# A change to a kernel

A Trainium2 kernel in Tile for eight cores. Each change is traced through the code before it is run; then its result is given, and at the end why.

## The inputs

From the reference program:

~~~python
kernel_name = 'mk_conv_attn_hybrid_d2_conv_nchw256_r4_20bed1'
~~~

The reference program's inputs, by name, type and shape, before any split over the cores:

~~~text
x: bfloat16 [8, 64, 16, 16]
L0_conv_w_reduce: bfloat16 [16, 64]
L0_conv_b_reduce: bfloat16 [16]
L0_conv_w_span: bfloat16 [144, 16]
L0_conv_b_span: bfloat16 [144]
L1_attn_att_w: bfloat16 [192]
L1_attn_z_w: bfloat16 [64, 128]
L1_attn_z_b: bfloat16 [64]
L1_attn_r_w: bfloat16 [64, 128]
L1_attn_r_b: bfloat16 [64]
L1_attn_f_w: bfloat16 [64, 128]
L1_attn_f_b: bfloat16 [64]
L1_ffn_router_w: bfloat16 [8, 64]
L1_ffn_w1: bfloat16 [8, 682, 64]
L1_ffn_w2: bfloat16 [8, 64, 682]
L1_ffn_w3: bfloat16 [8, 682, 64]
~~~

## The kernel

This version passes the check below.

~~~python
import numpy as np
import ml_dtypes
import concourse.bass as bass
from concourse import mybir
BF = mybir.dt.bfloat16
F32 = mybir.dt.float32
U32 = mybir.dt.uint32
ACT = mybir.ActivationFunctionType
OP = mybir.AluOpType
AX = mybir.AxisListType
H = 682
ORDER = ((0, 1, 2, 3, 4, 5), (0, 2, 1, 5, 3, 4), (0, 2, 1, 5, 3, 4), (2, 0, 1, 3, 4, 5))
J = 11
ALL = ("core_a", "core_b", "hbm")
def input_shard_spec():
    return {
        "x": (ALL, None, None, None),
        "L1_ffn_w1": (ALL, None, None),
        "L1_ffn_w2": (ALL, None, None),
        "L1_ffn_w3": (ALL, None, None),
    }
def _consts():
    ident = np.eye(128, dtype=np.float32)
    grp = np.zeros((128, 64))
    for g in range(16):
        grp[g, 4 * g:4 * g + 4] = 1.0
    cb = np.concatenate([ident, grp], 1).astype(ml_dtypes.bfloat16)
    avg = np.zeros((128, 128), np.float32)
    for p in range(128):
        for q in range(128):
            if (p % 64) // 2 == (q % 64) // 2:
                avg[p, q] = 1.0 / 512.0
    iot = np.tile(np.arange(8, dtype=np.float32), (128, 1))
    cf = np.concatenate([avg, iot], 1).astype(np.float32)
    return cb, cf
def kernel(tc, ins, outs):
    nc = tc.nc
    V, S, P, T, SY = nc.vector, nc.scalar, nc.gpsimd, nc.tensor, nc.sync
    out = outs[0]
    cb_np, cf_np = _consts()
    cb_d = nc.inline_tensor(cb_np, name="constb")
    cf_d = nc.inline_tensor(cf_np, name="constf")
    with tc.tile_pool(name="sb", bufs=1) as sb, \
            tc.tile_pool(name="wk", bufs=2) as wk, \
            tc.tile_pool(name="ps", bufs=1, space=bass.MemoryType.PSUM) as ps, \
            tc.manual_schedule():
        def pst(tag, shape, dt=F32, name=None):
            return ps.tile(shape, dt, name=name, tag=tag, bufs={"A": 2, "B": 2, "C": 1, "D": 1, "E": 1, "F": 1}[tag])
        def warm(tile, n):
            for _ in range(n):
                T.matmul(tile[:], wz[:, 0:128], wz[:], start=True, stop=True)
        x = ins["x"]
        xo = sb.tile([128, 128], BF, name="xo")
        xh = sb.tile([128, 32], BF, name="xh")
        cf = sb.tile([128, 136], F32, name="cf")
        cb = sb.tile([128, 192], BF, name="cb")
        wr2 = sb.tile([49, 128], BF, name="wr2")
        wspb = sb.tile([16, 9, 17], BF, name="wspb")
        bsp = sb.tile([16, 9], BF, name="bsp")
        brr = sb.tile([1, 49], BF, name="brr")
        ones = sb.tile([1, 128], BF, name="ones")
        epsr = sb.tile([1, 3], F32, name="epsr")
        onesf = sb.tile([1, 128], F32, name="onesf")
        aw = sb.tile([11, 64], BF, name="aw")
        zrf = sb.tile([64, 3, 128], BF, name="zrf")
        brow = sb.tile([128, 192], BF, name="brow")
        wn = sb.tile([62, 2, 11, 64], BF, name="wn")
        w2n = sb.tile([64, 704], BF, name="w2n")
        mineW = sb.tile([128, 6, 3, 64], BF, name="mineW")
        everyW = sb.tile([128, 3, 8, 2, 3, 64], BF, name="everyW")
        gp = sb.tile([128, 10, 18], BF, name="gp")
        mhalf = sb.tile([128, 2], F32, name="mhalf")
        pwarm = sb.tile([128, 2], F32, name="pwarm")
        wz = sb.tile([128, 256], BF, name="wz")
        WR = sb.tile([128, 49], BF, name="WR")
        WS = sb.tile([49, 9, 128], BF, name="WS")
        S.preload_act_table(ACT.Exp)
        V.memset(wz[:], 0.0)
        V.memset(wr2[:], 0.0)
        V.memset(brr[:], 1.0)
        V.memset(w2n[:, H:704], 0.0)
        V.memset(mhalf[:], -0.5)
        V.memset(epsr[:], 0.0)
        V.memset(epsr[:, 1:2], 1e-5)
        V.memset(onesf[:], 1.0)
        V.memset(ones[:], 1.0)
        V.memset(WS[:], 0.0)
        V.memset(gp[:], 0.0)
        V.memset(mineW[:, 0:5, 0:2, 62:64], 0.0)
        V.memset(mineW[:, 5, :, :], 0.0)
        xt = x[0, :, :, :].tensor
        ws_src = ins["L0_conv_w_span"][:, :]
        with nc.allow_non_contiguous_dma(reason="small weights"):
            SY.dma_start(out=xo[:], in_=x.rearrange("o c (h r) w -> o h c (r w)", h=2)[0])
            SY.dma_start(out=cf[:], in_=cf_d[:, :])
            SY.dma_start(out=wspb[:, :, 0:16], in_=bass.AP(ws_src.tensor, 0, [[144, 16], [16, 9], [1, 16]]))
            SY.dma_start(out=cb[:], in_=cb_d[:, :])
            SY.dma_start(out=wr2[0:16, 0:64], in_=ins["L0_conv_w_reduce"][:, :])
            SY.dma_start(out=wr2[32:48, 64:128], in_=ins["L0_conv_w_reduce"][:, :])
            SY.dma_start(out=xh[:], in_=bass.AP(xt, 112, [[0, 2], [256, 64], [1, 32]]))
            SY.dma_start(out=wn[:, 0], in_=ins["L1_ffn_w1"].rearrange("o (j p) c -> (o p) j c", j=J))
            SY.dma_start(out=wn[:, 1], in_=ins["L1_ffn_w3"].rearrange("o (j p) c -> (o p) j c", j=J))
            for i, nme in enumerate(("z", "r", "f")):
                SY.dma_start(out=zrf[:, i, :], in_=ins[f"L1_attn_{nme}_w"][:, :])
            for i in range(2):
                SY.dma_start(out=w2n[32 * i:32 * i + 32, 0:H],
                             in_=bass.AP(ins["L1_ffn_w2"][:, :, :].tensor, 2 * H * i, [[4 * H, 16], [H, 2], [1, H]]))
            P.dma_start(out=bsp[:], in_=ins["L0_conv_b_span"].rearrange("(g k) -> g k", k=9))
            P.dma_start(out=brr[:, 0:16], in_=ins["L0_conv_b_reduce"].rearrange("(p o) -> p o", p=1))
            P.dma_start(out=aw[0:3, :], in_=ins["L1_attn_att_w"].rearrange("(t f) -> t f", t=3))
            P.dma_start(out=aw[3:11, :], in_=ins["L1_ffn_router_w"][:, :])
        P.memset(pwarm[:], 1.0)
        P.tensor_tensor(pwarm[:], pwarm[:], mhalf[:], OP.pow)
        ident = cb[:, 0:128]
        egrp = cb[0:16, 128:192]
        avg = cf[:, 0:128]
        iota8 = cf[:, 128:136]
        P.tensor_copy(wspb[:, :, 16], bsp[:])
        P.tensor_copy(brr[:, 32:48], brr[:, 0:16])
        gst = pst("B", [128, 3], F32, name="gst")
        s12 = sb.tile([128, 3], F32, name="s12")
        sq = sb.tile([128, 128], BF, name="sq")
        V.tensor_reduce(s12[:, 0:1], xo[:], AX.X, OP.add)
        V.tensor_scalar(s12[:, 2:3], s12[:, 0:1], -1.0, None, OP.mult)
        S.activation(sq[:], xo[:], ACT.Square, accum_out=s12[:, 1:2])
        T.matmul(gst[:], onesf[:], epsr[:], start=True, stop=False)
        T.matmul(gst[:], avg, s12[:], start=False, stop=True)
        nv = sb.tile([128, 1], F32, name="nv")
        rstd = sb.tile([128, 1], F32, name="rstd")
        V.tensor_scalar(nv[:], gst[:, 0:1], gst[:, 2:3], gst[:, 1:2], OP.mult, OP.add)
        P.tensor_tensor(rstd[:], nv[:], mhalf[:, 0:1], OP.pow)
        with nc.allow_non_contiguous_dma(reason="small weights"):
            for i in range(3):
                P.dma_start(out=brow[:, 64 * i:64 * i + 64],
                            in_=bass.AP(ins[f"L1_attn_{'zrf'[i]}_b"][:].tensor, 0, [[0, 128], [1, 64]]))
        wsps = (pst("A", [49, 5, 64], F32, name="wsp0"), pst("A", [49, 4, 64], F32, name="wsp1"))
        for i, (k0, k1) in enumerate(((0, 5), (5, 9))):
            for k in range(k0, k1):
                for o in (0, 32):
                    T.matmul(wsps[i][o:o + 17, k - k0, :], wspb[:, k, :], egrp, start=True, stop=True)
            for h in range(2):
                o = slice(32 * h, 32 * h + 17)
                S.copy(WS[o, k0:k1, 64 * h:64 * h + 64], wsps[i][o, :, :])
        wrp = pst("C", [128, 49], BF, name="wrp")
        T.transpose(wrp[:], wr2[:], ident[0:49, 0:49])
        hidp = pst("B", [49, 128], F32, name="hidp")
        T.matmul(hidp[:], brr[:], ones[:], start=True, stop=False)
        V.tensor_scalar(gp[:, 1:9, 1:17], xo[:].rearrange("p (r w) -> p r w", w=16), gst[:, 0:1],
                        rstd[:, 0:1], OP.subtract, OP.mult)
        V.tensor_copy(WR[:], wrp[:])
        V.tensor_scalar(gp[0:64, 9, 1:17], xh[0:64, 16:32], gst[0:64, 0:1], rstd[0:64, 0:1],
                        OP.subtract, OP.mult)
        V.tensor_scalar(gp[64:128, 0, 1:17], xh[64:128, 0:16], gst[64:128, 0:1], rstd[64:128, 0:1],
                        OP.subtract, OP.mult)
        T.matmul(hidp[:].rearrange("p (r w) -> p r w", w=16), WR[:], gp[:, 1:9, 1:17],
                 start=False, stop=True)
        hid = sb.tile([49, 128], BF, name="hid")
        V.tensor_scalar(hid[:], hidp[:], 0.0, None, OP.max)
        prod = sb.tile([128, 9, 128], BF, name="prod")
        kms = sb.tile([128, 2, 8, 16], BF, name="kms")
        tps = pst("D", [128, 2, 64], F32, name="tps")
        tpf = tps[:].rearrange("p h c -> p (h c)")
        T.matmul(tpf, xo[:], ident, start=True, stop=False)
        def win(k0, n):
            i, j = divmod(k0, 3)
            g0 = gp[:, i:i + 8, j:j + 16]
            step = 1 if j + n <= 3 else 16
            return bass.AP(g0.tensor, g0.offset, [list(g0.ap[0]), [step, n], [18, 8], [1, 16]])
        groups = ((0, 2, "A", V), (7, 2, "F", P), (3, 2, "A", V), (2, 1, "B", V), (5, 2, "C", V))
        kmt = {}
        for k0, n, tag, eng in groups:
            km = pst(tag, [128, n, 8, 16], F32, name=f"km{k0}")
            kmt[k0] = km
            for j in range(n):
                T.matmul(km[:, j].rearrange("p r w -> p (r w)"), WS[:, k0 + j, :], hid[:],
                         start=True, stop=True)
        S.copy(kms[:], kmt[7][:])
        for k0, n, tag, eng in groups:
            eng.tensor_tensor(prod[:, k0:k0 + n, :].rearrange("p k (r w) -> p k r w", w=16),
                              kms[:] if eng is P else kmt[k0][:], win(k0, n), OP.mult)
        order = (0, 1, 3, 4, 2, 7, 8, 5, 6)
        for k in order:
            T.matmul(tpf, prod[:, k, :], ident, start=False, stop=(k == order[-1]))
        wtp = pst("F", [64, 2, 3, 64], BF, name="wtp")
        for a in range(2):
            for i in range(3):
                T.transpose(wtp[:, a, i, :], zrf[:, i, 64 * a:64 * a + 64], ident[0:64, 0:64])
        WT = sb.tile([64, 2, 192], BF, name="WT")
        awp = pst("B", [64, 11], BF, name="awp")
        T.transpose(awp[:], aw[:], ident[0:11, 0:11])
        awT = sb.tile([64, 11], F32, name="awT")
        rwT = sb.tile([64, 8], BF, name="rwT")
        S.copy(awT[:], awp[:])
        S.copy(rwT[:], awp[:, 3:11])
        w13p = pst("B", [128, 11, 64], BF, name="w13p")
        for j in range(J):
            for s in range(2):
                T.transpose(w13p[64 * s:64 * s + 64, j, 0:62], wn[:, s, j, :], ident[0:62, 0:62])
        S.copy(mineW[:, 0:5, 0:2, 0:62], w13p[:, 0:10, 0:62].rearrange("p (u a) f -> p u a f", a=2))
        S.copy(mineW[:, 5, 0, 0:62], w13p[:, 10, 0:62])
        w2p = pst("E", [128, 6, 64], BF, name="w2p")
        for j in range(J + 1):
            o = 62 * min(j, J - 1)
            T.transpose(w2p[64 * (j % 2):64 * (j % 2) + 64, j // 2, :], w2n[:, o:o + 64], ident[0:64, 0:64])
        l = sb.tile([128, 2, 64], BF, name="l")
        TH = sb.tile([128, 2, 256], F32, name="TH")
        st1 = sb.tile([128, 2, 9], F32, name="st1")
        st2 = sb.tile([128, 2, 9], F32, name="st2")
        for st in (st1, st2):
            P.memset(st[:, :, 6:9], 0.0)
            P.memset(st[:, :, 8:9], 64e-5)
        mv1 = sb.tile([128, 2, 2], F32, name="mv1")
        rs1 = sb.tile([128, 2], F32, name="rs1")
        V.bn_stats(st1[:, 0, 0:6], tps[:, 0, :])
        V.bn_stats(st1[:, 1, 0:6], tps[:, 1, :])
        V.bn_aggr(mv1[:, 0, :], st1[:, 0, :])
        V.bn_aggr(mv1[:, 1, :], st1[:, 1, :])
        V.tensor_copy(WT[:, :, 0:64], wtp[:, :, 0, :])
        V.tensor_scalar(WT[:, :, 64:192], wtp[:, :, 1:3, :].rearrange("p c a b -> p c (a b)"), 0.5, None, OP.mult)
        for h in range(2):
            P.tensor_tensor(rs1[:, h:h + 1], mv1[:, h, 1:2], mhalf[:, 0:1], OP.pow)
        for h in range(2):
            V.tensor_scalar(l[:, h, :], tps[:, h, :], mv1[:, h, 0:1], rs1[:, h:h + 1],
                            OP.subtract, OP.mult)
            if h == 0:
                V.tensor_copy(mineW[:, 0:5, 2, :], w2p[:, 0:5, :])
                P.tensor_scalar(brow[:, 64:192], brow[:, 64:192], 0.5, None, OP.mult)
        catT = sb.tile([64, 256], BF, name="catT")
        qT = sb.tile([64, 256], BF, name="qT")
        for h in range(2):
            ltA = pst("A", [64, 128], BF, name="ltA")
            ltB = pst("B", [64, 128], BF, name="ltB")
            T.transpose(ltA[:], l[:, h, :], ident)
            T.transpose(ltB[:], l[:, h, :], ident)
            V.tensor_scalar(qT[:, 128 * h:128 * h + 128], ltA[:], awT[:, 2:3], awT[:, 1:2],
                            OP.mult, OP.add)
            S.copy(catT[:, 128 * h:128 * h + 128], ltB[:])
        nmx = sb.tile([128, 2], F32, name="nmx")
        sm = sb.tile([128, 2], F32, name="sm")
        rc = sb.tile([128, 2], F32, name="rc")
        Pm = sb.tile([128, 2, 256], BF, name="Pm")
        PT = sb.tile([128, 2, 2, 128], BF, name="PT")
        U = sb.tile([128, 2, 192], BF, name="U")
        gpre = sb.tile([128, 2, 192], F32, name="gpre")
        m2 = sb.tile([128, 2, 128], F32, name="m2")
        ms = sb.tile([128, 2, 64], F32, name="ms")
        t2 = sb.tile([128, 2, 64], F32, name="t2")
        def f_ug(h):
            for a, dst in enumerate((gs, us)):
                T.matmul(dst[:, h, :], catT[:, 128 * h:128 * h + 128], WT[:, a, :], start=True, stop=True)
        gs = pst("C", [128, 2, 192], F32, name="gs")
        us = pst("F", [128, 2, 192], F32, name="us")
        g1 = sb.tile([128, 2, 192], F32, name="g1")
        def f_g1(h):
            if h == 1:
                V.tensor_copy(U[:, h], us[:, h])
            V.tensor_tensor(g1[:, h], gs[:, h], brow[:], OP.add)
            if h == 0:
                S.copy(U[:, h], us[:, h])
        f_ug(0)
        f_g1(0)
        scs = []
        for it in range(2):
            scs.append(pst("AB"[it], [128, 256], F32, name="sc"))
            T.matmul(scs[it][:], qT[:, 128 * it:128 * it + 128], catT[:], start=True, stop=True)
        f_ug(1)
        S.copy(mineW[0:64, 5, 1, :], w2p[0:64, 5, :])
        S.copy(mineW[64:128, 5, 2, :], w2p[64:128, 5, :])
        P.tensor_copy(TH[:, :, 0:64], l[:])
        with tc.collective(replica_groups=[list(range(8))], shared_outs=[everyW[:]], sems=3) as cc:
            for g, recv in enumerate(cc.sems):
                cc.remote_dma_broadcast_einops(everyW[:, g], mineW[:, 2 * g:2 * g + 2], remote_sem=recv,
                                               repeat="R p u a f -> S p R u a f")
            for g, recv in enumerate(cc.sems):
                cc.wait_inc(recv, 16, acquire=[everyW[:, g]])
        for it in range(2):
            V.tensor_reduce(nmx[:, it:it + 1], scs[it][:], AX.X, OP.max, negate=True)
        f_g1(1)
        ptps = []
        for it in range(2):
            S.activation(Pm[:, it, :], scs[it][:], ACT.Exp, bias=nmx[:, it:it + 1],
                         accum_out=sm[:, it:it + 1])
            ptp = pst("AB"[it], [128, 2, 128], BF, name="ptp")
            for jt in range(2):
                T.transpose(ptp[:, jt, :], Pm[:, it, 128 * jt:128 * jt + 128], ident)
            V.tensor_copy(PT[:, it], ptp[:])
            V.reciprocal(rc[:, it:it + 1], sm[:, it:it + 1])
        for it in range(2):
            g2 = pst("AB"[it], [128, 192], F32, name="g2")
            for jt in range(2):
                T.matmul(g2[:], PT[:, it, jt, :], U[:, jt, :], start=(jt == 0), stop=(jt == 1))
            V.scalar_tensor_tensor(gpre[:, it, :], g2[:], rc[:, it:it + 1], g1[:, it, :], OP.mult, OP.add)
            S.activation(TH[:, it, 64:256], gpre[:, it, :], ACT.Tanh)
        S.preload_act_table(ACT.Silu)
        mv2 = sb.tile([128, 2, 2], F32, name="mv2")
        rs2 = sb.tile([128, 2], F32, name="rs2")
        n = sb.tile([128, 2, 64], BF, name="n")
        wt0 = pst("E", [128, 256], F32, name="wt0")
        warm(wt0, 14)
        def f_m2(h):
            V.scalar_tensor_tensor(m2[:, h, :], TH[:, h, 128:256], 1.0, TH[:, h, 0:128], OP.add, OP.mult)
        def f_ms(h):
            V.tensor_tensor(ms[:, h, :], m2[:, h, 0:64], m2[:, h, 64:128], OP.add)
        def f_t2(h):
            V.scalar_tensor_tensor(t2[:, h, :], ms[:, h, :], 0.5, tps[:, h, :], OP.mult, OP.add)
        def f_bn(h):
            V.bn_stats(st2[:, h, 0:6], t2[:, h, :])
        def f_ag(h):
            V.bn_aggr(mv2[:, h, :], st2[:, h, :])
            P.tensor_tensor(rs2[:, h:h + 1], mv2[:, h, 1:2], mhalf[:, 0:1], OP.pow)
        for f, h in ((f_m2, 0), (f_ms, 0), (f_m2, 1), (f_t2, 0), (f_ms, 1), (f_bn, 0), (f_ag, 0),
                     (f_t2, 1), (f_bn, 1), (f_ag, 1)):
            f(h)
        for h in range(2):
            V.tensor_scalar(n[:, h, :], t2[:, h, :], mv2[:, h, 0:1], rs2[:, h:h + 1],
                            OP.subtract, OP.mult)
        nT = sb.tile([128, 256], BF, name="nT")
        for h in range(2):
            ntp = pst("CF"[h], [128, 128], BF, name="ntp")
            for o in (0, 64):
                T.transpose(ntp[o:o + 64, :], n[:, h, :], ident)
            if h == 0:
                warm(wt0, 2)
            (V.tensor_copy if h == 1 else S.copy)(nT[:, 128 * h:128 * h + 128], ntp[:])
        res = sb.tile([128, 2, 64], F32, name="res")
        t2s = sb.tile([128, 2, 2, 64], BF, name="t2s")
        for h in range(2):
            P.tensor_copy(res[:, h].rearrange("p (i a q) -> p i a q", i=2, q=2),
                          t2[:, h].rearrange("p (a i q) -> p i a q", i=2, q=2))
        def emit_residual(ep):
            for o in range(2):
                P.tensor_tensor(res[:], res[:], ye[:, ep, :, o], OP.add)
            if ep == 1:
                P.tensor_copy(t2s[:, 0], res[:])
                P.tensor_tensor(t2s[:, 1], res[:], t2s[:, 0], OP.subtract)
        ye = sb.tile([128, 4, 2, 2, 64], BF, name="ye")
        chunks = []
        for ep in range(4):
            chunks += [(ep, d) for d in ORDER[ep]]
        NCH = len(chunks)
        hhs = {}
        ys = {}
        late = []
        mults = {}
        h1t = [pst(t, [128, 2, 256], F32, name="h1") for t in "AAE"]
        h3t = [pst(t, [128, 2, 256], F32, name="h3") for t in "BBDF"]
        def emit_h(c):
            ep, d = chunks[c]
            w = 2 if d < 5 else 1
            h1 = h1t[c % 3]
            h3 = h3t[c % 4 if c < 23 else 0]
            sl = wk.tile([128, 2, 256], BF, name="sl", bufs=NCH)
            hh = wk.tile([128, 2, 256], BF, name="hh", bufs=NCH)
            hhs[c] = hh
            toks = (slice(0, 128), slice(128, 256)) if c == 0 else (slice(0, 256),)
            banks = [(h1t[2], h3t[2]), (h1, h3)][-len(toks):]
            for tk, (h1, h3) in zip(toks, banks):
                for o in range(2):
                    e = 2 * ep + o
                    for s, hp in ((0, h1), (1, h3)):
                        r = slice(64 * s, 64 * s + 64)
                        if w == 2:
                            T.matmul(hp[:, o, tk], everyW[r, d // 2, e, d % 2, 0:2, :].rearrange("p a b -> p (a b)"),
                                     nT[r, tk], start=True, stop=True)
                        else:
                            T.matmul(hp[64 * o:64 * o + 64, 0, tk], everyW[r, 2, e, 1, 0, :], nT[r, tk],
                                     start=True, stop=True)
                S.activation(sl[:, 0:w, tk], h1[:, 0:w, tk], ACT.Silu)
            while late:
                late.pop()()
            def copy_and_multiply():
                h3s = wk.tile([128, 2, 256], BF, name="h3s", bufs=4)
                S.copy(h3s[:], h3[:])
                P.tensor_tensor(hh[:], sl[:], h3s[:], OP.mult)
            def multiply():
                for tk, (_, h3) in zip(toks, banks):
                    V.tensor_tensor(hh[:, 0:w, tk], sl[:, 0:w, tk], h3[:, 0:w, tk], OP.mult)
            if pooled(c):
                late.append(copy_and_multiply)
            else:
                mults[c] = multiply
        def pooled(c):
            return chunks[c][1] == 2 and chunks[c][0] > 0
        pend = list(range(NCH))
        counts = {}
        yys = {}
        stores = []
        def emit_ys(now, limit):
            for c in list(pend):
                if limit and c // 6 == pend[0] // 6 and now >= max(c + (6 if pooled(c) else 4), c // 6 * 6 + 6):
                    pend.remove(c)
                    emit_y(c)
                    limit -= 1
        def emit_y(c):
            ep, d = chunks[c]
            k = counts.get(ep, 0)
            counts[ep] = k + 1
            if k == 0:
                if ep < 3:
                    yy = pst("C", [128, 2, 2, 64], F32, name="y")
                    yys[ep] = yy
                    ys[ep] = (yy[:, 0], yy[:, 1])
                else:
                    ys[ep] = (pst("C", [128, 2, 64], F32, name="yl")[:],
                              h3t[3][:, 0, 0:128].rearrange("p (o f) -> p o f", o=2))
            y = ys[ep]
            hh = hhs[c]
            for h in range(2):
                for o in range(2):
                    e = 2 * ep + o
                    wsl = everyW[:, d // 2, e, d % 2, 2 if d < 5 else 1 + o, :]
                    T.matmul(y[h][:, o, :], hh[:, o if d < 5 else 0, 128 * h:128 * h + 128], wsl,
                             start=(k == 0 and (h == 0 or ep == 3) and o == 0), stop=(k == 5), skip_group_check=True)
            if k == 5 and ep < 3:
                stores.append(lambda: V.tensor_tensor(ye[:, ep], yys[ep][:], bc(gt[:, 0, 2 * ep:2 * ep + 1], [[8, 2], [1, 2], [0, 64]]), OP.mult))
        def emit_acc(eps, halves=(0, 1)):
            for h in halves:
                o_ = accs[h]
                for ep in eps:
                    for o in range(2):
                        T.matmul(o_, ye[:, ep, h, o, :], dgl[:, o, :] if (ep, h) == (3, 1) else ident,
                                 start=(ep == 2 and o == 0), stop=(ep == 3 and o == 1),
                                 skip_group_check=True)
                    if ep == 2:
                        for part in range(2):
                            T.matmul(o_, t2s[:, part, h, :], ident, start=False, stop=False,
                                     skip_group_check=True)
        vs = sb.tile([128, 2, 8], F32, name="vs")
        ix = sb.tile([128, 2, 8], U32, name="ix")
        ls = sb.tile([128, 2, 8], F32, name="ls")
        ixf = sb.tile([128, 2, 8], F32, name="ixf")
        dv = sb.tile([128, 2, 8], F32, name="dv")
        et = sb.tile([128, 2, 8], F32, name="et")
        e1 = sb.tile([128, 2, 8], F32, name="e1")
        e2 = sb.tile([128, 2, 8], F32, name="e2")
        ss = sb.tile([128, 2], F32, name="ss")
        den = sb.tile([128, 2], F32, name="den")
        gg = sb.tile([128, 2, 2], F32, name="gg")
        ga = sb.tile([128, 2, 8], F32, name="ga")
        gb = sb.tile([128, 2, 8], F32, name="gb")
        gt = sb.tile([128, 2, 8], F32, name="gt")
        eq = sb.tile([128, 2, 2, 8], F32, name="eq")
        def bc(ap, dims):
            return bass.AP(ap.tensor, ap.offset, [list(ap.ap[0])] + dims)
        def router_0():
            lg = pst("C", [128, 2, 8], F32, name="lg")
            for h in range(2):
                T.matmul(lg[:, h, :], nT[0:64, 128 * h:128 * h + 128], rwT[:], start=True, stop=True)
            S.copy(ls[:], lg[:])
        def router_1():
            for h in range(2):
                V.max(vs[:, h, :], ls[:, h, :])
            for h in range(2):
                V.max_index(ix[:, h, :], vs[:, h, :], ls[:, h, :])
            P.tensor_tensor(dv[:], vs[:], bc(vs[:], [[8, 2], [0, 8]]), OP.subtract)
            P.tensor_copy(ixf[:, :, 0:2], ix[:, :, 0:2])
        def router_2():
            S.activation(et[:], dv[:], ACT.Tanh, scale=0.5)
            P.tensor_scalar(e1[:], et[:], -1.0, 1.0, OP.mult, OP.add)
            P.tensor_scalar(e2[:], et[:], 1.0, None, OP.add)
            V.tensor_tensor(eq[:], bc(iota8, [[0, 2], [0, 2], [1, 8]]), bc(ixf[:], [[1, 2], [8, 2], [0, 8]]),
                            OP.is_equal)
        def router_3():
            V.reciprocal(e1[:], e1[:])
            P.tensor_tensor(e1[:], e1[:], e2[:], OP.mult)
        def router_4():
            V.tensor_reduce(ss[:], e1[:], AX.X, OP.add)
            P.tensor_scalar(den[:], ss[:], 1e-9, None, OP.mult)
            P.tensor_tensor(den[:], den[:], e1[:, :, 0], OP.add)
            P.tensor_tensor(den[:], den[:], e1[:, :, 1], OP.add)
        def router_5():
            V.reciprocal(den[:], den[:])
            P.tensor_tensor(gg[:], e1[:, :, 0:2], bc(den[:], [[1, 2], [0, 2]]), OP.mult)
            P.tensor_tensor(eq[:], eq[:], bc(gg[:], [[1, 2], [2, 2], [0, 8]]), OP.mult)
            P.tensor_tensor(gt[:], eq[:, 0], eq[:, 1], OP.add)
        dgl = sb.tile([128, 2, 128], BF, name="dgl")
        Y_STEPS = {8: 3, 10: 3, 12: 2, 14: 3, 15: 3, 17: 3, 18: 2, 19: 3, 21: 3}
        for c in range(NCH + 3):
            if c == NCH - 1:
                mults.pop(c - 3)()
                accs = (h1t[0][0:64, 0, 0:128], h3t[1][0:64, 0, 0:128])
                emit_acc((2,), (0,))
            if c < NCH:
                emit_h(c)
            if c == 0:
                router_0()
            for m in sorted(mults):
                if m <= c - min(3, max(0, c - 6)):
                    mults.pop(m)()
                    while stores:
                        stores.pop()()
                        if c < 20:
                            emit_residual(0 if c < 14 else 1)
            for f, at in ((router_1, 0), (router_2, 2), (router_3, 3), (router_4, 4), (router_5, 6)):
                if at == c:
                    f()
            if c in Y_STEPS:
                emit_ys(c, Y_STEPS[c])
            if c == 11:
                for o in range(2):
                    P.tensor_scalar(dgl[:, o, :], ident, gt[:, 1, 6 + o:7 + o], None, OP.mult)
            if c == NCH - 1:
                for q in (19, 20, 18):
                    emit_y(q)
                mults.pop(21)()
                emit_acc((2,), (1,))
        for c in (21, 22, 23):
            emit_y(c)
        mine = sb.tile([64, 256], BF, name="mine")
        V.tensor_tensor(ye[:, 3, 0], ys[3][0], bc(gt[:, 0, 6:7], [[1, 2], [0, 64]]), OP.mult)
        S.copy(ye[:, 3, 1], ys[3][1])
        emit_acc((3,))
        V.tensor_copy(mine[:, 0:128], accs[0])
        S.copy(mine[:, 128:256], accs[1])
        every = sb.tile([128, 2, 512], BF, name="every")
        with tc.collective(replica_groups=[list(range(8))], shared_outs=[every[:]], sems=2) as cc:
            for i, recv in enumerate(cc.sems):
                cc.remote_dma_broadcast_einops(every[:, i, :], mine[32 * i:32 * i + 32, :], remote_sem=recv,
                                               repeat="R (a b) f -> S (R a) (b f)", sizes={"a": 16, "b": 2})
            for i, recv in enumerate(cc.sems):
                cc.wait_inc(recv, 16, acquire=[every[:, i, :]])
                SY.dma_start(out=out.rearrange("b (a i q) h w -> (b a) i (q h w)", a=16, i=2)[:, i],
                             in_=every[:, i, :])
~~~

## The check

Each version is built for the chip and then run in the instruction-level simulator with its race detector on. The run must end, and the outputs must be finite and agree with the reference within bounds. A version can fail by a data race, a semaphore race, a deadlock, NaN or inf, wrong values, a read of memory that it has not written, or a refusal by the build. The simulator fills memory that was never written with NaN and refuses most reads of bytes that still belong to an earlier tile. Tile gives a tile its slot at its first write; tiles of one tag take their slots in the order in which the code first writes them, while other ready work may be reordered; a deadlock over slots is found when the kernel is built.

## Change 1, to the kernel above

~~~diff
--- before.py
+++ after.py
@@ -385,6 +385,7 @@
         counts = {}
         yys = {}
         stores = []
+        yes_done = [0]
         def emit_ys(now, limit):
             for c in list(pend):
                 if limit and c // 6 == pend[0] // 6 and now >= max(c + (6 if pooled(c) else 4), c // 6 * 6 + 6):
@@ -474,7 +475,8 @@
             P.tensor_tensor(eq[:], eq[:], bc(gg[:], [[1, 2], [2, 2], [0, 8]]), OP.mult)
             P.tensor_tensor(gt[:], eq[:, 0], eq[:, 1], OP.add)
         dgl = sb.tile([128, 2, 128], BF, name="dgl")
-        Y_STEPS = {8: 3, 10: 3, 12: 2, 14: 3, 15: 3, 17: 3, 18: 2, 19: 3, 21: 3}
+        Y_STEPS = {8: 3, 9: 3, 12: 2, 14: 3, 15: 3, 17: 3, 18: 2, 19: 3, 21: 3}
+        YE_STEPS = (11, 17, 22)
         for c in range(NCH + 3):
             if c == NCH - 1:
                 mults.pop(c - 3)()
@@ -487,7 +489,8 @@
             for m in sorted(mults):
                 if m <= c - min(3, max(0, c - 6)):
                     mults.pop(m)()
-                    while stores:
+                    if stores and c >= YE_STEPS[yes_done[0]]:
+                        yes_done[0] += 1
                         stores.pop()()
                         if c < 20:
                             emit_residual(0 if c < 14 else 1)
~~~

### Trace

1. Hunks in diff order.
 - Hunk 1 adds the Python list `yes_done = [0]`; no device memory.
 - Hunk 2 changes the `Y_STEPS` key 10 to 9, which moves matmuls into tag "C" (`yys[0]`) reading `hhs` and `everyW`, and adds `YE_STEPS = (11, 17, 22)`.
 - Hunk 3 turns `while stores:` into `if stores and c >= YE_STEPS[yes_done[0]]`, which gates the multiply `yys[ep]` -> `ye[:, ep]` and `emit_residual`.

2. Which y's move? At c=8, `now >= max(c + 4, 6)` admits chunks 0 to 4, and limit 3 takes 0, 1, 2. At c=9 chunk 5 needs 9, so 3, 4, 5 are all taken. The limit is then 0, so chunk 6 is refused by `limit`. The passing order took the same three at 10. The value k still runs 0 to 5 over chunks 0 to 5, so the start and stop flags fall on the same matmuls.

3. Are the `hh` tiles of 3, 4, 5 written before c=9? The threshold `m <= c - min(3, max(0, c - 6))` at c=5 is 5, so each mult up to 5 is emitted in its own trip; at c=6 it is 6. None of these is pooled, because `pooled` needs ep > 0. `hh` has bufs=24, so no slot is recycled. All the writers stand earlier in the program, and Tile orders the cross-engine read.

4. Does the earlier PE work form a cycle? At trip 9 the PE has `emit_h(9)` then y(3..5). These wait only for V's multiplies of trips 3 to 5, which wait on h matmuls issued before. Tag "C" was taken by `lg` at c=0, read by `S.copy(ls[:], lg[:])`, and then by `yys[0]` at c=8; no new allocation appears at 9. The wait graph points backwards only.

5. When does the ep 0 store pop? It is appended at c=9, after that trip's mult loop. At c=10 the threshold is 7; chunk 7 is (ep 1, d 2), pooled, hence in `late`, and 8 is above 7. No mult runs, so nothing pops. At c=11 the threshold is 8: mult 8 runs, 11 >= `YE_STEPS[0]`, the store is emitted, `yes_done` becomes 1, and `emit_residual(0)` follows because 11 < 14. The store reads `gt`, written by `router_5` at c=6. The passing code appended at 10 and also popped at 11.

6. Does the next "C" tile follow that read? At c=12 limit 2 takes chunks 6 and 8 (7 needs 13), allocating `yys[1]`. The last reader of `yys[0]` was emitted at 11, so the single slot can be released to it.

7. Middle trip, ep 1. At 14 chunks 7, 9, 10 go; at 15 chunk 11 goes and the store is appended. At c=16 the threshold is 13; chunk 13 is pooled and 12 was already popped at 15, so no mult runs. At c=17 mult 14 runs, 17 >= `YE_STEPS[1]`, the store pops and `emit_residual(1)` writes `t2s`. The y's at 17 need 18, so none go; at 18 chunks 12 and 14 allocate `yys[2]`, after the reader.

8. Last store, ep 2. At 19 chunks 13 and 15 go, and at 21 chunks 16 and 17 complete k=5, appending the store after the loop. Chunk 18 needs 24. At c=22 the threshold is 19, mult 19 runs, and 22 >= `YE_STEPS[2]`; the store pops and `yes_done` is 3. At c=23 `emit_acc((2,), (0,))` reads `ye[:, 2]`, written by the store emitted one trip earlier. The ep 3 "yl" tile comes later too, through `emit_y(19)`.

9. Can `YE_STEPS[3]` be indexed? Only ep < 3 appends a store, so after three pops `stores` is empty and the `and` stops before the index. Can `if` drop a second store that `while` took? At most one is pending at any trip, by steps 5, 7 and 8.

10. Bank sharing by the moved y: "C" holds only y; the h tiles use A, B, D, E, F. The Trainium skill's PSUM page warns that a second start clears a whole bank's bits; the only start in ep 0 is k=0, h=0, o=0, at c=8 as before. No start of another group falls in that bank between c=8 and the store.

11. Weighing: the three gates 11, 17, 22 equal the trips at which stores already popped, so the effective change is three y groups issued one trip sooner. The riskiest new access is y(5) at c=9 reading `hhs[5]`, closed by its multiply at c=5. No fault is found; the forecast is a pass.

Verdict before the run: it passes the check (chance of passing: 96 in 100).

### Result

The version passed the check.

## Why change 1 passed

A near version deadlocked:

~~~text
concourse.bass_interp.DeadlockException: Deadlock detected!
Tile yl_783 (needed by I-784, InstMatmult from kernel.py::413) is waiting for a slot of tag 'C' of pool 'ps' (bufs=1); all of that tag's slots are held by y_712.
If the tiles on a line above must be live at the same time, raise bufs= for their tag or give some of them another tag.
Core 0, ins I-785, InstMatmult from kernel.py::413 deadlocked waiting for instruction I-784, InstMatmult from kernel.py::413 to start in instruction I-785
Core 0, ins I-786, InstMatmult from kernel.py::413 deadlocked waiting for instruction I-785, InstMatmult from kernel.py::413 to start in instruction I-786
[cut]
~~~

From that version to this one:

~~~diff
--- before.py
+++ after.py
@@ -476,6 +476,6 @@
             P.tensor_tensor(gt[:], eq[:, 0], eq[:, 1], OP.add)
         dgl = sb.tile([128, 2, 128], BF, name="dgl")
-        Y_STEPS = {8: 3, 9: 3, 12: 2, 14: 3, 15: 3, 17: 3, 18: 2, 19: 3, 21: 3, 23: 3}
-        YE_STEPS = (11, 17, 23)
+        Y_STEPS = {8: 3, 9: 3, 12: 2, 14: 3, 15: 3, 17: 3, 18: 2, 19: 3, 21: 3}
+        YE_STEPS = (11, 17, 22)
         for c in range(NCH + 3):
             if c == NCH - 1:
~~~

The place that could break is the last `ye` store. `emit_ys` appends it at c=21, after chunks 16 and 17. It is the reader that frees the tag "C" tile `yys[2]`, and it pops only inside the mult loop. At c=22 the threshold is 19, so mult 19 runs and 22 >= 22 emits the store. This precedes `emit_acc((2,), (0,))`, and it precedes `emit_y`, which allocates "yl" from "C", at c=23.

In the near version the gate is 23. At c=22 it refuses. At c=23 mult 20 was already taken by `mults.pop(c - 3)()`, so the loop (threshold 20) runs nothing. At c=24 mult 21 is already gone through `mults.pop(21)()`. The store would come at c=25, with mult 22. By then `emit_y` has asked for "yl", and the message says y_712 (likely `yys[2]`) holds the slot.

Likely the cycle closes because `emit_acc((2,), (1,))` sits behind those matmuls on the PE. It reads `ye[:, 2]` ahead of the store in code order, so the store must wait for it. The entry `23: 3` admits no chunk: 18 to 23 all need now >= 24. The deciding rule, one slot for "C" freed only after its last reader, comes from the message and the code.

On a chip. No chip run of this version is shown, and a pass in the simulator leaves that open.

The trace in hindsight. The forecast was right. Step 8 decided it: appended at 21, popped at 22 with mult 19, ahead of the `emit_acc` and "yl" of c=23. It did not say that c=23's loop has no mult to run, which makes 22 the last usable gate.

Step 10 has one false statement: ""C" holds only y". `lg` uses tag "C" at c=0, as step 4 says, and so do `wrp`, `km5`, `gs` and one `ntp` earlier. They are allocated before `yys[0]`, so the conclusion stands.

The recounts of steps 2, 3 and 5 to 9 agree: trips 9, 11, 12, 15, 17, 18, 21, 22, and at most one store pending. The pass settles the slot order for this build; no step rests on left-out lines.

To carry over. When a change gates the reader that frees a single-slot PSUM tag, list the trips in which the enclosing loop body runs at all, and confirm that the reader is emitted before the next tile of that tag is first written.
